# A change to a kernel

A Trainium2 kernel in raw Bass. Each change is traced through the code before it is run; then its result is given, and at the end why.

## The inputs

The reference program's inputs, by name, type and shape:

~~~text
x: float32 [16, 128, 256]
ctx_1024: float32 [16, 128, 128]
fside_BxSx2_0: float32 [16, 128, 2]
L0_attn_Wi: float32 [256, 256]
L0_attn_Wf: float32 [256, 256]
L0_attn_Wg: float32 [256, 256]
L0_attn_Wo: float32 [256, 256]
L0_attn_g_norm_weight: float32 [256]
L0_xattn_Wq: float32 [256, 256]
L0_xattn_Wkv: float32 [128, 512]
L0_xattn_Wout: float32 [256, 256]
L0_xattn_bout: float32 [256]
L0_ffn_w_gate: float32 [1024, 256]
L0_ffn_w_up: float32 [1024, 256]
L0_ffn_w_down: float32 [256, 1024]
~~~

## The kernel

This version passes the check below. Parts that the changes do not touch are left out, as marked.

~~~python
from contextlib import ExitStack
import concourse.bass as bass
from concourse import mybir
ALU = mybir.AluOpType
ACT = mybir.ActivationFunctionType
AX = mybir.AxisListType
F32 = mybir.dt.float32
F16 = mybir.dt.float16
P = 128
EPS = 1e-5
QMAX = 127.0
ROUND = 1536.0
def wait(eng, sem, value):
    if isinstance(value, int) and value <= 0:
        return
    eng.wait_ge(sem, value)
def skewed(eng, n, stages, step):
    def peeled(s):
        step(*[s - k if 0 <= s - k < n else None for k in range(stages)])
    for s in range(stages - 1):
        peeled(s)
    with eng.Fori(stages - 1, n) as s:
        step(*[s - k for k in range(stages)])
    for s in range(n, n + stages - 1):
        peeled(s)
def mixer_layer(nc, ctx, res, x, weights, gnw, B, S, D):
    G = 2
# ... lines 28 to 34 stand in the diff
        return ctx.enter_context(nc.sbuf_tensor(name, shape, dt))
    def sem(name):
        return ctx.enter_context(nc.semaphore(name))
    W = sb("W", [P, 4, DC, D])
    Wlow = sb("Wlow", [P, 4, DC, D], F16)
    Wter = sb("Wter", [P, 4, DC, D], F16)
    WT = sb("WT", [P, DC, 4, D], F16)
# ... lines 42 to 46 left out
    junk = sb("junk", [P, 3, G, D], F16)
# ... lines 48 to 50 left out
    U = sb("U", [P, G, D], F16); XT = sb("XT", [P, G, DC, P], F16)
# ... lines 52 to 56 left out
    t0 = sb("t0", [P, 8, G]); orms = sb("orms", [P, B]); oclip = sb("oclip", [P, B]); oinv = sb("oinv", [P, G])
    nmean_r = sb("nmean_r", [P, B]); wmean_q = sb("wmean_q", [P, 1])
    UO = sb("UO", [P, G, D], F16); OT = sb("OT", [P, G, DC, P], F16)
    Y = sb("Y", [P, B, D]); ysum = sb("ysum", [P, B]); nmean = sb("nmean", [P, B])
    yvar = sb("yvar", [P, B]); rstd = sb("rstd", [P, B]); t1 = sb("t1", [P, G])
    X1S = sb("X1S", [P, G, D]); X1T = sb("X1T", [P, G, DC, P])
# ... lines 63 to 73 left out
    Y_done = sem("Y_done"); mean_done = sem("mean_done"); var_done = sem("var_done"); t1_done = sem("t1_done")
    rstd_done = sem("rstd_done"); x1_done = sem("x1_done"); x1s_done = sem("x1s_done"); x1T_done = sem("x1T_done")
# ... lines 76 to 84 left out
    ps_y = psum[:, 7, :].rearrange("p (g d) -> p g d", g=G)
    ps_w = [psum16[:, 4 + c, :] for c in range(DC)]
    ps_tot = psum[:, 7, 0:4]
    def span(t):
        return slice(t * G, (t + 1) * G) if isinstance(t, int) else bass.ds(t * G, G)
# ... lines 90 to 95 left out
    with nc.Block() as block:
# ... lines 97 to 104 left out
        def _(pool):
# ... lines 106 to 113 left out
            nc.gpsimd.tensor_tensor(xr[:], xvar[:], K.mhalf[:], ALU.pow).then_inc(xr_done, 1)
            def step(f, m, b, c, d):
                if d is not None:
                    pool.wait_ge(var_done, d + 1)
                    nc.gpsimd.tensor_tensor(t1[:], yvar[:, span(d)], K.eps[:, 0:G], ALU.add).then_inc(t1_done, 1)
                    pool.wait_ge(t1_done, d + 1)
                    nc.gpsimd.tensor_tensor(rstd[:, span(d)], t1[:], K.mhalf[:, 0:G], ALU.pow).then_inc(rstd_done, 1)
                if b is not None:
# ... lines 122 to 125 left out
                    nc.gpsimd.tensor_tensor(t0[:, 1], t0[:, 0], K.eps[:, 0:G], ALU.add).then_inc(pool_chain, 1)
                    pool.wait_ge(pool_chain, n + 2)
                    nc.gpsimd.tensor_tensor(t0[:, 2], t0[:, 1], K.mhalf[:, 0:G], ALU.pow).then_inc(pool_chain, 1)
# ... lines 129 to 137 left out
                    nc.gpsimd.tensor_tensor(t0[:, 6], t0[:, 5], K.eps[:, 0:G], ALU.add).then_inc(orms_done, 1)
                    pool.wait_ge(orms_done, n + 2)
                    nc.gpsimd.tensor_tensor(t0[:, 7], t0[:, 6], K.mhalf[:, 0:G], ALU.pow).then_inc(orms_done, 1)
                    pool.wait_ge(orms_done, n + 3)
                    nc.gpsimd.tensor_tensor(orms[:, s], t0[:, 7], t0[:, 3], ALU.mult).then_inc(orms_done, 1)
                if c is not None:
                    pool.wait_ge(Y_done, c + 1)
# ... lines 145 to 150 stand in the diff
            act.preload_act_table_set("silu_and_others")
            for n in range(4):
                act.wait_ge(w_in[n], 16)
                act.activation(Wlow[:, n], W[:, n], ACT.Abs,
                               accum_out=wabs[:, n:n + 1]).then_inc(wabs_done, 1)
            for b in range(B):
                act.wait_ge(x_in[b // 4], 16)
                act.activation(GG[:, b, :], X[:, b, :], ACT.Square, scale=ROOT, accum_out=xsq[:, b:b + 1]).then_inc(xsq_done, 1)
            act.wait_ge(xsq_done, B)
            def step(f, m, b, c, d):
                if d is not None:
                    act.wait_ge(mean_done, d + 1)
                    wait(act, var_done, d)
                    for k in range(G):
                        ins = act.activation(junk[:, 0, k], tile(Y, d, k), ACT.Square, bias=nmean_r[:, one(d, k)], scale=ROOT,
                                             accum_out=yvar[:, one(d, k)])
                    ins.then_inc(var_done, 1)
# ... lines 168 to 200 left out
        def _(dve):
# ... lines 202 to 242 left out
            def step(f, m, b, c, d):
# ... lines 244 to 272 left out
                if c is not None:
                    dve.wait_ge(oT_done, c + 1)
                    wait(dve, y_done, c)
                    dve.tensor_scalar(OT[:], ps_ot, -ROUND, None, ALU.add).then_inc(OT_done, 1)
                if f is not None:
                    dve.wait_ge(xT_done, f + 1)
                    wait(dve, ifg_done, f)
                    dve.tensor_scalar(XT[:], ps_xt, -ROUND, None, ALU.add).then_inc(XT_done, 1)
                if m is not None:
# ... lines 282 to 284 left out
                    dve.scalar_tensor_tensor(out=flat(NI[:]), in0=flat(TF[:]), scalar=-1.0, in1=flat(SI[:]), op0=ALU.add,
                                             op1=ALU.mult).then_inc(ni_done, 1)
                if d is not None:
                    dve.wait_ge(rstd_done, d + 1)
                    wait(dve, x1_done, d)
                    wait(dve, x1T_done, d)
                    for k in range(G):
                        ins = dve.tensor_scalar(X1S[:, k], tile(Y, d, k), nmean[:, one(d, k)], rstd[:, one(d, k)],
                                                ALU.add, ALU.mult)
                    ins.then_inc(x1s_done, 1)
                if c is not None:
                    dve.wait_ge(y_done, c + 1)
                    for k in range(G):
                        ins = dve.scalar_tensor_tensor(out=tile(Y, c, k), in0=ps_y[:, k], scalar=do[:, one(c, k)],
# ... lines 299 to 307 stand in the diff
                    dve.wait_ge(ft_done, m + 1)
                    dve.wait_ge(niT_done, m + 1)
                    wait(dve, sh_done, m)
                    for k in range(GP):
                        ins = dve.tensor_tensor_scan(H2[:, k], FT[:, k], ps_ni[:, k], 0.0, ALU.mult, ALU.subtract)
                    ins.then_inc(scan_done, 1)
            skewed(dve, NG, 5, step)
        @block.tensor
        def _(pe):
            pe.wait_ge(consts, 1)
            pe.wait_ge(wabs_done, 4)
            pe.matmul(ps_tot, ones[:], wabs[:], start=True, stop=True).then_inc(wtot_done, 1)
            pe.wait_ge(consts, 3)
            pe.wait_ge(wter_done, 4)
            for c in range(DC):
                for n in range(4):
                    for o in range(DC):
                        ins = pe.transpose(ps_w[c][:, (n * DC + o) * P:(n * DC + o + 1) * P],
                                           Wter[:, n, o, c * P:(c + 1) * P], ident16[:])
# ... lines 327 to 329 left out
            def step(f, m, b, c, d):
# ... lines 331 to 415 left out
SHIFT_ROW = 32768.0
ROPE_BASE = 10000.0
def attention_tables(nc, ctx, res, ctx_in, pos, Wq, Wkv, Wout, bout, B, S, D, HD):
    WqS, WkvS, WoutS, boutS, qcos, qsin, kcos, ksin, exp_scale = res
# ... lines 420 to 423 left out
    def sb(name, shape, dt=F32):
        return ctx.enter_context(nc.sbuf_tensor(name, shape, dt))
    def sem(name):
        return ctx.enter_context(nc.semaphore(name))
# ... lines 428 to 434 left out
    wq_in = sem("wq_in"); wkv_in = sem("wkv_in"); wrest_in = sem("wrest_in"); pos_in = sem("pos_in"); ctx_in_sem = sem("ctx_in")
    big_done = sem("big_done"); bigall_done = sem("bigall_done"); step_done = sem("step_done")
    arg_done = sem("arg_done"); sin_done = sem("sin_done")
    with nc.Block() as block:
        @block.sync
        def _(sp):
            sp.dma_start(pos_all[:].rearrange("p (b a) -> p b a", a=PD), pos.rearrange("b s a -> s b a")).then_inc(pos_in, 16)
            sp.dma_start(WqS[:], Wq.rearrange("(c p) d -> p c d", p=P)).then_inc(wq_in, 16)
# ... lines 443 to 449 stand in the diff
            pool.wait_ge(big_done, 3)
            nc.gpsimd.partition_all_reduce(bigall[:], big[:], P, bass.bass_isa.ReduceOp.max).then_inc(bigall_done, 1)
        @block.vector
        def _(dve):
# ... lines 454 to 459 left out
            dve.tensor_scalar(arg[:, 1], arg[:, 0], HALF_PI, None, ALU.add).then_inc(step_done, 1)
            dve.wait_ge(step_done, NF + 1)
            dve.tensor_scalar(turns[:], arg[:], 1.0 / TWO_PI, ROUND32, ALU.mult, ALU.add).then_inc(step_done, 1)
            dve.wait_ge(step_done, NF + 2)
            dve.tensor_scalar(turns_i[:], turns[:], -ROUND32, None, ALU.add).then_inc(step_done, 1)
            dve.wait_ge(step_done, NF + 3)
            dve.scalar_tensor_tensor(out=arg1[:], in0=turns_i[:], scalar=-TWO_PI_HI, in1=arg[:], op0=ALU.mult,
                                     op1=ALU.add).then_inc(step_done, 1)
            dve.wait_ge(step_done, NF + 4)
            dve.scalar_tensor_tensor(out=arg2[:], in0=turns_i[:], scalar=TWO_PI_HI - TWO_PI, in1=arg1[:], op0=ALU.mult,
                                     op1=ALU.add).then_inc(step_done, 1)
# ... lines 471 to 473 left out
            dve.tensor_reduce(big[:, 0:1], WqS[:], AX.XY, ALU.max, apply_absolute_value=True).then_inc(big_done, 1)
            dve.wait_ge(wkv_in, 16)
            dve.tensor_reduce(big[:, 1:2], WkvS[:, 0:D], AX.X, ALU.max, apply_absolute_value=True).then_inc(big_done, 1)
# ... lines 477 to 485 left out
            dve.scalar_tensor_tensor(out=exp_scale[:], in0=sg[:, 0:1], scalar=float(HD) ** -0.5, in1=sg[:, 2:3],
# ... lines 487 to 493 left out
            for f, cos, sin in ((3, qcos, qsin), (4, kcos, ksin)):
# ... lines 495 to 498 left out
        @block.scalar
        def _(act):
            act.preload_act_table_set("silu_and_others")
# ... lines 502 to 514 stand in the diff
        return ctx.enter_context(nc.semaphore(name))
# ... lines 516 to 538 stand in the diff
    AT_done = sem("AT_done"); aT_done = sem("aT_done"); ATT_done = sem("ATT_done"); y_done = sem("y2_done")
    Y_done = sem("Y2_done"); mean_done = sem("mean2_done"); var_done = sem("var2_done"); t1_done = sem("t12_done")
    rstd_done = sem("rstd2_done")
# ... lines 542 to 550 stand in the diff
    ps_at = psum[:, 7, 0:D].rearrange("p (c q) -> p c q", q=P)
# ... lines 552 to 581 stand in the diff
            run(step)(sp)
        @block.gpsimd
        def _(pool):
            def heads(ap):
                return ap.rearrange("p (h a e) -> p h a e", a=NA, e=2)
            nc.gpsimd.memset(QA[:], 0.0)
            nc.gpsimd.memset(KA[:], 0.0).then_inc(filled, 1)
            for v in V:
                nc.gpsimd.memset(v[:], 0.0)
# ... lines 591 to 598 stand in the diff
                c = cos[:].rearrange("p (b a) -> p b a", a=NA)[:, t, :].unsqueeze(1).unsqueeze(3).broadcast_to([P, H, NA, 2])
                s = sin[:].rearrange("p (b a) -> p b a", a=2 * NA)[:, t, :].unsqueeze(1).broadcast_to([P, H, 2 * NA])
                s = s.rearrange("p h (a e) -> p h a e", e=2)
                nc.gpsimd.tensor_tensor(heads(a[:]), heads(x), c, ALU.mult)
                nc.gpsimd.tensor_tensor(heads(b[:])[:, :, :, 0], heads(x)[:, :, :, 1], s[:, :, :, 0], ALU.mult)
# ... lines 604 to 618 stand in the diff
                    pool.wait_ge(q1_done, t0 + 1)
# ... lines 620 to 839 stand in the diff
    DC, IC = D // P, I // P
    n_w = 3
    def sb(name, shape, dt=F32):
        return ctx.enter_context(nc.sbuf_tensor(name, shape, dt))
    def sem(name):
        return ctx.enter_context(nc.semaphore(name))
    raw = sb("raw", [P, n_w, IC * D])
    low = sb("low", [P, n_w, IC * D], F16)
    ter = sb("ter", [P, n_w, IC * D], F16)
    wabs = sb("fwabs", [P, n_w]); thr = sb("fthr", [P, n_w]); nthr = sb("fnthr", [P, n_w])
    w_in = [sem(f"fw_in{n}") for n in range(n_w)]
    abs_done = sem("abs_done"); tot_done = sem("tot_done"); mean_done = sem("fmean_done"); thr_done = sem("fthr_done")
    low_done = sem("low_done"); ter_done = sem("ter_done"); T_done = sem("T_done"); WT_done = sem("fWT_done")
    ps_t = [psum16[:, b, :] for b in range(2 * n_w)]
    ps_tot = psum[:, 7, 0:n_w]
    with nc.Block() as block:
        @block.sync
        def _(sp):
# ... lines 858 to 861 left out
        def _(act):
            act.preload_act_table_set("silu_and_others")
            for n in range(n_w):
                act.wait_ge(w_in[n], 16)
                act.activation(low[:, n], raw[:, n], ACT.Abs, accum_out=wabs[:, n:n + 1]).then_inc(abs_done, 1)
# ... lines 867 to 900 left out
def ffn_layer(nc, ctx, res, out, B, S, D, I):
    X2, FW, ident16, K, wmean, psum, psum16 = res
    DC, IC = D // P, I // P
# ... lines 904 to 907 left out
    def sb(name, shape, dt=F32):
        return ctx.enter_context(nc.sbuf_tensor(name, shape, dt))
    def sem(name):
        return ctx.enter_context(nc.semaphore(name))
# ... lines 912 to 915 left out
    t0 = sb("ft0", [P, 4]); hq = sb("hq", [P, B]); hs = sb("hs", [P, B])
    UH = sb("UH", [P, I], F16); HT = sb("HT", [P, IC, P], F16)
    Y = sb("FY", [P, B, D]); ysum = sb("fysum", [P, B]); nmean = sb("fnmean", [P, B]); yvar = sb("fyvar", [P, B])
    rstd = sb("frstd", [P, B]); nmean_r = sb("fnmean_r", [P, B]); t1 = sb("ft1", [P, 1]); junk = sb("fjunk", [P, D], F16)
# ... lines 920 to 925 left out
    mean_done = sem("fmean3_done"); var_done = sem("fvar_done"); t1_done = sem("ft1_done"); rstd_done = sem("frstd_done")
# ... lines 927 to 931 left out
    ps_y = psum[:, 6, 0:D]
    def col(t):
        return slice(t, t + 1) if isinstance(t, int) else bass.ds(t, 1)
    def par(t):
        return t % 2
    STAGES = 4
# ... lines 938 to 947 left out
    with nc.Block() as block:
# ... lines 949 to 955 left out
        def _(pool):
            def step(ph, t0_, t1_, t2, t3):
                if t3 is not None:
                    pool.wait_ge(var_done, t3 + 1)
                    nc.gpsimd.tensor_tensor(t1[:], yvar[:, col(t3)], K.eps[:, 0:1], ALU.add).then_inc(t1_done, 1)
                    pool.wait_ge(t1_done, t3 + 1)
                    nc.gpsimd.tensor_tensor(rstd[:, col(t3)], t1[:], K.mhalf[:, 0:1], ALU.pow).then_inc(rstd_done, 1)
                if t1_ is not None:
                    n = 4 * t1_
                    pool.wait_ge(habs_done, t1_ + 1)
                    nc.gpsimd.tensor_tensor(t0[:, 0:1], habs[:, col(t1_)], us[:, col(t1_)], ALU.mult).then_inc(chain, 1)
                    pool.wait_ge(chain, n + 1)
                    nc.gpsimd.tensor_tensor(t0[:, 1:2], t0[:, 0:1], K.inv_qmax[:, 0:1], ALU.mult).then_inc(chain, 1)
                    pool.wait_ge(chain, n + 2)
                    nc.gpsimd.tensor_tensor(t0[:, 2:3], t0[:, 1:2], K.eps[:, 0:1], ALU.add).then_inc(chain, 1)
                    pool.wait_ge(chain, n + 3)
                    nc.gpsimd.tensor_tensor(hs[:, col(t1_)], t0[:, 2:3], wmean[:, DOWN:DOWN + 1], ALU.mult)
                    nc.gpsimd.tensor_tensor(t0[:, 3:4], t0[:, 2:3], K.mone[:, 0:1], ALU.pow).then_inc(chain, 1)
                    pool.wait_ge(chain, n + 4)
                    nc.gpsimd.tensor_tensor(hq[:, col(t1_)], t0[:, 3:4], us[:, col(t1_)], ALU.mult).then_inc(hscale_done, 1)
                if t2 is not None:
                    pool.wait_ge(Y_done, t2 + 1)
                    nc.gpsimd.tensor_tensor(nmean[:, col(t2)], ysum[:, col(t2)], K.mean[:, 0:1], ALU.mult)
                    nc.gpsimd.tensor_tensor(nmean_r[:, col(t2)], ysum[:, col(t2)], K.mean_r[:, 0:1],
                                            ALU.mult).then_inc(mean_done, 1)
            run(pool, step)
        @block.scalar
        def _(act):
            act.preload_act_table_set("silu_and_others")
            def step(ph, t0_, t1_, t2, t3):
                if t3 is not None:
                    act.wait_ge(mean_done, t3 + 1)
                    wait(act, var_done, t3)
                    act.activation(junk[:], Y[:, t3, :], ACT.Square, bias=nmean_r[:, col(t3)], scale=D ** -0.5,
                                   accum_out=yvar[:, col(t3)]).then_inc(var_done, 1)
                if t1_ is not None:
                    act.wait_ge(gate_done, t1_ + 1)
                    wait(act, hh_done, t1_)
                    act.activation(SG[:], ps_gate.rearrange("p b c -> p (b c)"), ACT.Silu,
                                   scale=gs[:, col(t1_)]).then_inc(sg_done, 1)
                if t2 is not None:
                    act.wait_ge(hT_done, t2 + 1)
                    wait(act, y_done, t2)
                    act.activation(HT[:], ps_hT, ACT.Copy, bias=-ROUND).then_inc(HT_done, 1)
            run(act, step)
        @block.vector
        def _(dve):
# ... lines 1003 to 1012 left out
            def step(ph, t0_, t1_, t2, t3):
# ... lines 1014 to 1043 left out
        def _(pe):
            def step(ph, t0_, t1_, t2, t3):
                if t2 is not None:
                    pe.wait_ge(uh_done, t2 + 1)
                    wait(pe, HT_done, t2)
                    for c in range(IC):
                        ins = pe.transpose(ps_hT[:, c], UH[:, c * P:(c + 1) * P], ident16[:])
                    ins.then_inc(hT_done, 1)
                if t0_ is not None:
                    pe.wait_ge(u_done, t0_ + 1)
                    wait(pe, XT_done, t0_)
                    for c in range(DC):
                        ins = pe.transpose(ps_x[:, c], U[:, c * P:(c + 1) * P], ident16[:])
                    ins.then_inc(xT_done, 1)
                    pe.wait_ge(XT_done, t0_ + 1)
                    for psx, w, free, done in ((ps_gate, gateT, sg_done, gate_done), (ps_up, upT, hh_done, up_done)):
                        wait(pe, free, t0_)
                        for n in range(2):
                            for c in range(DC):
                                ins = pe.matmul(psx[:, n], XT[:, c], w[c][:, 512 * n:512 * n + 512],
                                                start=(c == 0), stop=(c == DC - 1))
                        ins.then_inc(done, 1)
                if t2 is not None:
                    pe.wait_ge(HT_done, t2 + 1)
                    wait(pe, Y_done, t2)
                    for c in range(IC):
                        ins = pe.matmul(ps_y, HT[:, c], downT[:, c], start=(c == 0), stop=(c == IC - 1))
                    ins.then_inc(y_done, 1)
            run(pe, step)
class Constants:
    def __init__(self, sb, width):
        self.mhalf = sb("mhalf", [P, width])
        self.mone = sb("mone", [P, width])
        self.eps = sb("eps", [P, width])
        self.mean = sb("mean_factor", [P, width])
        self.mean_r = sb("mean_r_factor", [P, width])
        self.inv_qmax = sb("inv_qmax", [P, width])
def decoder_layer(nc, x, ctx_in, pos, Wi, Wf, Wg, Wo, gnw, Wq, Wkv, Wout, bout, w_gate, w_up, w_down, out):
    B, S, D = x.shape
    H = 32
    HD = D // H
    I = w_gate.shape[0]
    assert S == P and ctx_in.shape[2] == P
    with ExitStack() as ctx:
        def sb(name, shape, dt=F32):
            return ctx.enter_context(nc.sbuf_tensor(name, shape, dt))
        X1 = sb("X1", [P, B, D]); X2 = sb("X2", [P, B, D]); QS = sb("QS", [P, B, D])
        ident = sb("ident", [P, P]); ident16 = sb("ident16", [P, P], F16); ones = sb("ones", [P, P])
# ... lines 1092 to 1098 stand in the diff
        psum = ctx.enter_context(nc.psum_tensor("psum", [P, 8, 512], F32))
        psum16 = psum[:].bitcast(F16)
        with ExitStack() as c:
            attention_tables(nc, c, (WqS, WkvS, WoutS, boutS, qcos, qsin, kcos, ksin, exp_scale), ctx_in, pos,
# ... lines 1103 to 1112 stand in the diff
        with ExitStack() as c:
            ffn_layer(nc, c, (X2, FW, ident16, K, wmean, psum, psum16), out, B, S, D, I)
_INS = ['x', 'ctx_1024', 'fside_BxSx2_0', 'L0_attn_Wi', 'L0_attn_Wf', 'L0_attn_Wg', 'L0_attn_Wo',
        'L0_attn_g_norm_weight', 'L0_xattn_Wq', 'L0_xattn_Wkv', 'L0_xattn_Wout', 'L0_xattn_bout',
# ... lines 1117 to 1133 left out
~~~

## The check

Each version is built for the chip and then run in the instruction-level simulator with its race detector on. The run must end, and the outputs must be finite and agree with the reference within bounds. A version can fail by a data race, a semaphore race, a deadlock, NaN or inf, wrong values, a read of memory that it has not written, or a refusal by the build. The simulator fills memory that was never written with NaN and refuses most reads of bytes that still belong to an earlier tile.

## Change 1, to the kernel above

~~~diff
--- before.py
+++ after.py
@@ -28,7 +28,7 @@
     NG = B // G
     DC = D // P
     GP = G * DC
-    X, X1, QS, ident, ident16, ones, K, psum, psum16, WqS, wmean = res
+    X, X1, QS, ident, ident16, ones, K, psum, psum16, WqS, boutS, wmean = res
     ROOT = D ** -0.5
     I_, F_, G_, O_ = range(4)
     def sb(name, shape, dt=F32):
@@ -145,6 +145,10 @@
                     nc.gpsimd.tensor_tensor(nmean[:, span(c)], ysum[:, span(c)], K.mean[:, 0:G], ALU.mult)
                     nc.gpsimd.tensor_tensor(nmean_r[:, span(c)], ysum[:, span(c)], K.mean_r[:, 0:G],
                                             ALU.mult).then_inc(mean_done, 1)
+                if d is not None:
+                    pool.wait_ge(x1s_done, d + 1)
+                    nc.gpsimd.tensor_tensor(X1[:, span(d), :], X1S[:], boutS[:].unsqueeze(1).broadcast_to([P, G, D]),
+                                            ALU.add).then_inc(x1_done, 1)
             skewed(pool, NG, 5, step)
         @block.scalar
         def _(act):
@@ -299,9 +303,6 @@
                                                        in1=tile(X, c, k), op0=ALU.mult, op1=ALU.add,
                                                        accum_out=ysum[:, one(c, k)])
                     ins.then_inc(Y_done, 1)
-                if d is not None:
-                    dve.wait_ge(x1s_done, d + 1)
-                    dve.tensor_copy(X1[:, span(d), :], X1S[:]).then_inc(x1_done, 1)
                 if m is not None:
                     dve.wait_ge(tfT_done, m + 1)
                     dve.tensor_scalar(FT[:], ps_tf, 0.5, 0.5, ALU.mult, ALU.add).then_inc(ft_done, 1)
@@ -443,7 +444,7 @@
             sp.dma_start(WkvS[:], Wkv).then_inc(wkv_in, 16)
             sp.dma_start(ctx_all[:], ctx_in.rearrange("b s d -> s b d")).then_inc(ctx_in_sem, 16)
             sp.dma_start(WoutS[:], Wout.rearrange("(c p) d -> p c d", p=P)).then_inc(wrest_in, 16)
-            sp.dma_start(boutS[:], bout.rearrange("(a d) -> a d", a=1)).then_inc(wrest_in, 16)
+            sp.dma_start(boutS[:], bout.rearrange("(a d) -> a d", a=1).broadcast_to([P, D])).then_inc(wrest_in, 16)
             sp.wait_ge(wrest_in, 16 * 2)
         @block.gpsimd
         def _(pool):
@@ -502,13 +503,14 @@
             act.wait_ge(arg_done, 1)
             act.activation(sc[:], arg3[:], ACT.Sin).then_inc(sin_done, 1)
 def attention_layer(nc, ctx, res, ctx_in, B, S, D, H, HD):
-    X1, X2, QS, ident, ident16, ones, K, psum, psum16, WkvS, WoutS, boutS, qcos, qsin, kcos, ksin, exp_scale = res
+    X1, X2, QS, ident, ident16, K, psum, psum16, WkvS, WoutS, qcos, qsin, kcos, ksin, exp_scale = res
     DC = D // P
     R = P // 4
     NT = H // 4
     NCH = 4
     HC = H // NCH
     NA = HD // 2
+    NB = 4
     def sb(name, shape, dt=F32):
         return ctx.enter_context(nc.sbuf_tensor(name, shape, dt))
     def sem(name):
@@ -516,23 +518,24 @@
     CS = [sb(f"CS{i}", [P, P]) for i in range(2)]
     CT = sb("CT", [P, P])
     KS = sb("KS", [P, D])
-    V = [sb(f"V{i}", [P, H, R]) for i in range(4)]
+    V = [sb(f"V{i}", [P, H, R]) for i in range(NB)]
     rqA = sb("rqA", [P, D]); rqB = sb("rqB", [P, D]); rkA = sb("rkA", [P, D]); rkB = sb("rkB", [P, D])
     RQ = sb("RQ", [P, D]); RK = sb("RK", [P, D])
     QA = sb("QA", [P, H, R], F16); KA = sb("KA", [P, H, R], F16)
-    QT = [sb(f"QT{i}", [P, NT, P], F16) for i in range(2)]
-    KT = [sb(f"KT{i}", [P, NT, 4, P], F16) for i in range(2)]
+    QT = [sb(f"QT{i}", [P, NT, P], F16) for i in range(NB)]
+    KT = [sb(f"KT{i}", [P, NT, 4, P], F16) for i in range(NB)]
     M = sb("M", [P, 4, NT]); MN = sb("MN", [P, 4, NT], F16); MT = sb("MT", [H, P], F16)
     PB = [sb(f"PB{i}", [P, 2, HC // 2, P]) for i in range(2)]
     PO = sb("PO", [P, NCH, P]); rs = sb("rs", [P, H]); AT = sb("AT", [P, H, HD]); ATT = sb("ATT", [P, DC, P])
     Y = sb("Y2", [P, B, D]); ysum = sb("y2sum", [P, B]); nmean = sb("n2mean", [P, B]); yvar = sb("y2var", [P, B])
     rstd = sb("r2std", [P, B]); nmean_r = sb("n2mean_r", [P, B]); t1 = sb("t12", [P, 1]); junk = sb("junk2", [P, D], F16)
-    filled = sem("filled")
+    filled = sem("filled"); KT_filled = sem("KT_filled")
     c_in = [sem(f"c_in{i}") for i in range(2)]
     cT_done = sem("cT_done"); CT_done = sem("CT_done"); kv_done = sem("kv_done"); K_done = sem("K_done"); V_done = sem("V_done")
     rq_prod = sem("rq_prod"); rq_done = sem("rq_done"); rk_prod = sem("rk_prod"); rk_done = sem("rk_done")
     q1_done = sem("q1_done"); k1_done = sem("k1_done"); q2_done = sem("q2_done"); k2_done = sem("k2_done")
-    kT_done = sem("kT_done"); qT_done = sem("qT_done"); KT_done = sem("KT_done"); QT_done = sem("QT_done")
+    kT_done = sem("kT_done"); qT_done = sem("qT_done"); QT_done = sem("QT_done")
+    KT_low_done = sem("KT_low_done"); KT_high_done = sem("KT_high_done")
     L_done = sem("L_done"); max_done = sem("max_done"); mn_done = sem("mn_done"); mT_done = sem("mT_done")
     MT_done = sem("MT_done"); shift_in = sem("shift_in"); LT_done = sem("LT_done"); exp_done = sem("exp_done")
     pv_done = sem("pv_done"); PO_done = sem("PO_done"); poT_done = sem("poT_done"); rs_done = sem("rs_done")
@@ -542,9 +545,9 @@
     ps_L = psum[:, 0:2, :].rearrange("p b (h k) -> p b h k", k=P)
     ps_P = psum[:, 2:4, :].rearrange("p b (h k) -> p b h k", k=P)
     ps_T = psum16[:, 4, :].rearrange("p (t k) -> p t k", k=P)
+    ps_m = psum16[0:H, 4, 0:P]
     ps_kv = psum[:, 5, :]
     ps_c = psum[:, 5, 0:P]
-    ps_m = psum16[0:H, 5, 0:P]
     ps_v = psum[:, 6, :].rearrange("p (n q) -> p n q", q=P)
     ps_po = psum[:, 7, :]
     ps_heads = psum[:, 7, :].rearrange("p (h r) -> p h r", r=R // 2)
@@ -552,30 +555,31 @@
     ps_y = psum[:, 7, 0:D]
     def col(t):
         return slice(t, t + 1) if isinstance(t, int) else bass.ds(t, 1)
-    STAGES = 5
+    STAGES = 6
+    FIRST = 2
     def run(step):
         def sched(eng):
             def at(s):
-                step(s % 4, *[s - k if 0 <= s - k < B else None for k in range(STAGES)])
-            for s in range(STAGES - 1):
+                step(s % NB, *[s - k if 0 <= s - k < B else None for k in range(STAGES)])
+            for s in range(FIRST * NB):
                 at(s)
-            with eng.Fori(1, B // 4) as turn:
-                for u in range(4):
-                    step(u, *[turn * 4 + (u - k) for k in range(STAGES)])
+            with eng.Fori(FIRST, B // NB) as turn:
+                for u in range(NB):
+                    step(u, *[turn * NB + (u - k) for k in range(STAGES)])
             for s in range(B, B + STAGES - 1):
                 at(s)
         return sched
     with nc.Block() as block:
         @block.sync
         def _(sp):
-            def step(ph, t0, t1_, t2, t3, t4):
+            def step(ph, t0, t1_, t2, t3, t4, t5):
                 if t0 is not None:
                     i = ph % 2
                     wait(sp, cT_done, t0 - 1)
                     sp.dma_start(CS[i][:], ctx_in[t0]).then_inc(c_in[i], 16)
-                if t1_ is not None:
-                    i = (ph - 1) % 2
-                    sp.wait_ge(MT_done, t1_ + 1)
+                if t3 is not None:
+                    i = (ph - 3) % NB
+                    sp.wait_ge(MT_done, t3 + 1)
                     for j in range(4):
                         sp.dma_start(QT[i][R * j + 3 * HD:R * j + 3 * HD + 1, :, :],
                                      MT[NT * j:NT * j + NT, :]).then_inc(shift_in, 16)
@@ -591,8 +595,6 @@
             pool.wait_ge(filled, 1)
             nc.gpsimd.memset(KA[:, :, 3 * HD:3 * HD + 1], SHIFT_ROW).then_inc(filled, 1)
             pool.wait_ge(filled, 2)
-            for kt in KT:
-                nc.gpsimd.memset(kt[:], 0.0).then_inc(filled, 1)
             for i, v in enumerate(V):
                 nc.gpsimd.memset(v[:].rearrange("p (g e) r -> p g (e r)", e=2)[:, :, HD:2 * R:R + R // 2], 1.0).then_inc(filled, 1)
             def rotate(x, cos, sin, t, a, b, r, prod, done):
@@ -604,15 +606,16 @@
                 nc.gpsimd.tensor_tensor(heads(b[:])[:, :, :, 1], heads(x)[:, :, :, 0], s[:, :, :, 1], ALU.mult).then_inc(prod, 1)
                 pool.wait_ge(prod, t + 1)
                 nc.gpsimd.tensor_tensor(r[:], a[:], b[:], ALU.add).then_inc(done, 1)
-            def step(ph, t0, t1_, t2, t3, t4):
-                if t4 is not None:
-                    pool.wait_ge(var_done, t4 + 1)
-                    nc.gpsimd.tensor_tensor(t1[:], yvar[:, col(t4)], K.eps[:, 0:1], ALU.add).then_inc(t1_done, 1)
-                    pool.wait_ge(t1_done, t4 + 1)
-                    nc.gpsimd.tensor_tensor(rstd[:, col(t4)], t1[:], K.mhalf[:, 0:1], ALU.pow).then_inc(rstd_done, 1)
+            def step(ph, t0, t1_, t2, t3, t4, t5):
                 if t0 is not None:
                     wait(pool, q2_done, t0)
                     rotate(QS[:, t0, :], qcos, qsin, t0, rqA, rqB, RQ, rq_prod, rq_done)
+                if t5 is not None:
+                    pool.wait_ge(var_done, t5 + 1)
+                    nc.gpsimd.tensor_tensor(t1[:], yvar[:, col(t5)], K.eps[:, 0:1], ALU.add).then_inc(t1_done, 1)
+                    pool.wait_ge(t1_done, t5 + 1)
+                    nc.gpsimd.tensor_tensor(rstd[:, col(t5)], t1[:], K.mhalf[:, 0:1], ALU.pow).then_inc(rstd_done, 1)
+                if t0 is not None:
                     pool.wait_ge(K_done, t0 + 1)
                     wait(pool, k2_done, t0)
                     rotate(KS[:], kcos, ksin, t0, rkA, rkB, RK, rk_prod, rk_done)
@@ -620,220 +623,230 @@
                     wait(pool, qT_done, t0)
                     nc.gpsimd.tensor_tensor(QA[:, :, 2 * HD:3 * HD], RQ[:].rearrange("p (h d) -> p h d", d=HD),
                                             QA[:, :, 0:HD], ALU.subtract).then_inc(q2_done, 1)
+                if t4 is not None:
+                    pool.wait_ge(Y_done, t4 + 1)
+                    nc.gpsimd.tensor_tensor(nmean[:, col(t4)], ysum[:, col(t4)], K.mean[:, 0:1], ALU.mult)
+                    nc.gpsimd.tensor_tensor(nmean_r[:, col(t4)], ysum[:, col(t4)], K.mean_r[:, 0:1],
+                                            ALU.mult).then_inc(mean_done, 1)
+                if t0 is not None:
                     pool.wait_ge(k1_done, t0 + 1)
                     wait(pool, kT_done, t0)
                     nc.gpsimd.tensor_tensor(KA[:, :, HD:2 * HD], RK[:].rearrange("p (h d) -> p h d", d=HD),
                                             KA[:, :, 0:HD], ALU.subtract).then_inc(k2_done, 1)
-                if t3 is not None:
-                    pool.wait_ge(Y_done, t3 + 1)
-                    nc.gpsimd.tensor_tensor(nmean[:, col(t3)], ysum[:, col(t3)], K.mean[:, 0:1], ALU.mult)
-                    nc.gpsimd.tensor_tensor(nmean_r[:, col(t3)], ysum[:, col(t3)], K.mean_r[:, 0:1],
-                                            ALU.mult).then_inc(mean_done, 1)
             run(step)(pool)
         @block.scalar
         def _(act):
             act.preload_act_table_set("exp_and_others")
-            act.wait_ge(filled, 8)
-            def step(ph, t0, t1_, t2, t3, t4):
+            act.wait_ge(filled, 2 + NB)
+            act.wait_ge(KT_filled, 1)
+            def step(ph, t0, t1_, t2, t3, t4, t5):
                 def exp(c):
-                    if t2 is None:
+                    if t3 is None:
                         return
-                    act.wait_ge(LT_done, NCH * t2 + c + 1)
-                    wait(act, pv_done, NCH * t2 + c - 1)
+                    act.wait_ge(LT_done, NCH * t3 + c + 1)
+                    wait(act, pv_done, NCH * t3 + c - 1)
                     act.activation(PB[c % 2][:], ps_P, ACT.Exp, scale=exp_scale[:, 0:1]).then_inc(exp_done, 1)
-                if t3 is not None:
-                    act.wait_ge(pv_done, NCH * t3 + NCH)
-                    wait(act, poT_done, t3)
+                if t4 is not None:
+                    act.wait_ge(pv_done, NCH * t4 + NCH)
+                    wait(act, poT_done, t4)
                     act.activation(PO[:], ps_v, ACT.Copy).then_inc(PO_done, 1)
                 if t0 is not None:
                     act.wait_ge(cT_done, t0 + 1)
                     wait(act, kv_done, t0)
                     act.activation(CT[:], ps_c, ACT.Copy).then_inc(CT_done, 1)
-                if t4 is not None:
-                    act.wait_ge(mean_done, t4 + 1)
-                    wait(act, var_done, t4)
-                    act.activation(junk[:], Y[:, t4, :], ACT.Square, bias=nmean_r[:, col(t4)], scale=D ** -0.5,
-                                   accum_out=yvar[:, col(t4)]).then_inc(var_done, 1)
+                if t5 is not None:
+                    act.wait_ge(mean_done, t5 + 1)
+                    wait(act, var_done, t5)
+                    act.activation(junk[:], Y[:, t5, :], ACT.Square, bias=nmean_r[:, col(t5)], scale=D ** -0.5,
+                                   accum_out=yvar[:, col(t5)]).then_inc(var_done, 1)
                 exp(0)
                 if t0 is not None:
                     act.wait_ge(kv_done, t0 + 1)
                     wait(act, rk_prod, t0)
                     act.activation(KS[:], ps_kv[:, 0:D], ACT.Copy).then_inc(K_done, 1)
-                    vt = V[ph % 4][:].rearrange("p (g e) r -> p g (e r)", e=2)
+                    vt = V[ph][:].rearrange("p (g e) r -> p g (e r)", e=2)
                     vs = ps_kv[:, D:2 * D].rearrange("p (g e d) -> p g e d", e=2, d=HD)
                     wait(act, pv_done, NCH * (t0 - 3))
                     act.activation(vt[:, :, 0:HD], vs[:, :, 0], ACT.Copy)
                     act.activation(vt[:, :, R + R // 2:R + R // 2 + HD], vs[:, :, 1], ACT.Copy).then_inc(V_done, 1)
                 exp(1)
-                if t3 is not None:
-                    act.wait_ge(aT_done, t3 + 1)
-                    wait(act, y_done, t3)
+                if t1_ is not None:
+                    act.wait_ge(kT_done, t1_ + 1)
+                    wait(act, LT_done, NCH * (t1_ - 3))
+                    for j in range(2, 4):
+                        ins = act.activation(KT[(ph - 1) % NB][R * j:R * j + R, :, j], ps_T[R * j:R * j + R], ACT.Copy)
+                    ins.then_inc(KT_high_done, 1)
+                exp(2)
+                if t4 is not None:
+                    act.wait_ge(aT_done, t4 + 1)
+                    wait(act, y_done, t4)
                     act.activation(ATT[:], ps_at, ACT.Copy).then_inc(ATT_done, 1)
-                exp(2)
                 exp(3)
-                if t0 is not None:
-                    act.wait_ge(kT_done, t0 + 1)
-                    wait(act, LT_done, NCH * (t0 - 1))
-                    for j in range(2, 4):
-                        ins = act.activation(KT[ph % 2][R * j:R * j + R, :, j], ps_T[R * j:R * j + R], ACT.Copy)
-                    ins.then_inc(KT_done, 1)
             run(step)(act)
         @block.vector
         def _(dve):
-            dve.wait_ge(filled, 8)
-            def step(ph, t0, t1_, t2, t3, t4):
+            for kt in KT:
+                ins = dve.memset(kt[:].rearrange("p n j q -> p (n j q)"), 0.0)
+            ins.then_inc(KT_filled, 1)
+            dve.wait_ge(KT_filled, 1)
+            dve.wait_ge(filled, 2 + NB)
+            def step(ph, t0, t1_, t2, t3, t4, t5):
                 def rowmax(c):
-                    if t1_ is None:
+                    if t2 is None:
                         return
-                    dve.wait_ge(L_done, NCH * t1_ + c + 1)
+                    dve.wait_ge(L_done, NCH * t2 + c + 1)
                     if c == 0:
-                        wait(dve, mn_done, t1_)
+                        wait(dve, mn_done, t2)
                     dve.tensor_reduce(M[:, :, 2 * c:2 * c + 2].rearrange("p j n -> p n j"), ps_L, AX.X,
                                       ALU.max).then_inc(max_done, 1)
                 rowmax(0)
-                if t3 is not None:
-                    dve.wait_ge(poT_done, t3 + 1)
-                    wait(dve, AT_done, t3)
+                if t1_ is not None:
+                    dve.wait_ge(qT_done, t1_ + 1)
+                    wait(dve, LT_done, NCH * (t1_ - 3))
+                    dve.tensor_copy(QT[(ph - 1) % NB][:], ps_T).then_inc(QT_done, 1)
+                if t4 is not None:
+                    dve.wait_ge(poT_done, t4 + 1)
+                    wait(dve, AT_done, t4)
                     dve.reciprocal(rs[:], ps_heads[:, :, HD]).then_inc(rs_done, 1)
-                    dve.wait_ge(rs_done, t3 + 1)
-                    wait(dve, aT_done, t3)
+                rowmax(1)
+                if t4 is not None:
+                    dve.wait_ge(rs_done, t4 + 1)
+                    wait(dve, aT_done, t4)
                     dve.tensor_tensor(AT[:], ps_heads[:, :, 0:HD], rs[:].unsqueeze(2).broadcast_to([P, H, HD]),
                                       ALU.mult).then_inc(AT_done, 1)
-                rowmax(1)
-                if t4 is not None:
-                    dve.wait_ge(rstd_done, t4 + 1)
-                    dve.tensor_scalar(X2[:, t4, :], Y[:, t4, :], nmean[:, col(t4)], rstd[:, col(t4)], ALU.add, ALU.mult)
+                if t5 is not None:
+                    dve.wait_ge(rstd_done, t5 + 1)
+                    dve.tensor_scalar(X2[:, t5, :], Y[:, t5, :], nmean[:, col(t5)], rstd[:, col(t5)], ALU.add, ALU.mult)
                 rowmax(2)
+                if t1_ is not None:
+                    dve.wait_ge(kT_done, t1_ + 1)
+                    for j in range(2):
+                        ins = dve.tensor_copy(KT[(ph - 1) % NB][R * j:R * j + R, :, j], ps_T[R * j:R * j + R])
+                    ins.then_inc(KT_low_done, 1)
                 if t0 is not None:
                     dve.wait_ge(rq_done, t0 + 1)
                     wait(dve, qT_done, t0)
                     dve.tensor_copy(QA[:, :, 0:2 * HD].rearrange("p h (r d) -> p h r d", r=2),
                                     RQ[:].rearrange("p (h d) -> p h d", d=HD).unsqueeze(2).broadcast_to([P, H, 2, HD])).then_inc(q1_done, 1)
                 rowmax(3)
-                if t1_ is not None:
-                    dve.wait_ge(max_done, NCH * t1_ + NCH)
-                    wait(dve, mT_done, t1_)
-                    dve.tensor_scalar(MN[:], M[:],
-                                      -1.0 / SHIFT_ROW, None, ALU.mult).then_inc(mn_done, 1)
-                if t3 is not None:
-                    dve.wait_ge(y_done, t3 + 1)
-                    dve.scalar_tensor_tensor(out=Y[:, t3, :], in0=ps_y, scalar=1.0, in1=X1[:, t3, :], op0=ALU.mult,
-                                             op1=ALU.add, accum_out=ysum[:, col(t3)]).then_inc(Y_done, 1)
+                if t2 is not None:
+                    dve.wait_ge(max_done, NCH * t2 + NCH)
+                    wait(dve, mT_done, t2)
+                    dve.tensor_scalar(MN[:], M[:], -1.0 / SHIFT_ROW, None, ALU.mult).then_inc(mn_done, 1)
+                if t4 is not None:
+                    dve.wait_ge(y_done, t4 + 1)
+                    dve.scalar_tensor_tensor(out=Y[:, t4, :], in0=ps_y, scalar=1.0, in1=X1[:, t4, :], op0=ALU.mult,
+                                             op1=ALU.add, accum_out=ysum[:, col(t4)]).then_inc(Y_done, 1)
                 if t0 is not None:
                     dve.wait_ge(rk_done, t0 + 1)
                     wait(dve, kT_done, t0)
                     ka = KA[:].rearrange("p h (r d) -> p h r d", d=HD)
                     dve.tensor_copy(ka[:, :, 0:3:2], RK[:].rearrange("p (h d) -> p h d", d=HD).unsqueeze(2)
                                     .broadcast_to([P, H, 2, HD])).then_inc(k1_done, 1)
-                if t1_ is not None:
-                    dve.wait_ge(mT_done, t1_ + 1)
-                    wait(dve, shift_in, 64 * t1_)
+                if t2 is not None:
+                    dve.wait_ge(mT_done, t2 + 1)
+                    wait(dve, shift_in, 64 * t2)
                     dve.tensor_copy(MT[:], ps_m).then_inc(MT_done, 1)
-                if t0 is not None:
-                    dve.wait_ge(kT_done, t0 + 1)
-                    wait(dve, LT_done, NCH * (t0 - 1))
-                    for j in range(2):
-                        ins = dve.tensor_copy(KT[ph % 2][R * j:R * j + R, :, j], ps_T[R * j:R * j + R])
-                    ins.then_inc(KT_done, 1)
-                    dve.wait_ge(qT_done, t0 + 1)
-                    dve.tensor_copy(QT[ph % 2][:], ps_T).then_inc(QT_done, 1)
             run(step)(dve)
         @block.tensor
         def _(pe):
-            def step(ph, t0, t1_, t2, t3, t4):
+            pe.wait_ge(filled, 2 + NB)
+            def step(ph, t0, t1_, t2, t3, t4, t5):
                 def logits(c):
-                    if t1_ is None:
+                    if t2 is None:
                         return
-                    i = (ph - 1) % 2
+                    i = (ph - 2) % NB
                     if c == 0:
-                        pe.wait_ge(QT_done, t1_ + 1)
-                        pe.wait_ge(KT_done, 2 * t1_ + 2)
-                    wait(pe, max_done, NCH * t1_ + c)
+                        pe.wait_ge(QT_done, t2 + 1)
+                        pe.wait_ge(KT_low_done, t2 + 1)
+                        pe.wait_ge(KT_high_done, t2 + 1)
+                    wait(pe, max_done, NCH * t2 + c)
                     for b in range(2):
                         n = 2 * c + b
                         ins = pe.matmul(ps_L[:, b], QT[i][:, n], KT[i][:, n], start=True, stop=True)
                     ins.then_inc(L_done, 1)
                 def logitsT(c):
-                    if t2 is None:
+                    if t3 is None:
                         return
-                    i = (ph - 2) % 2
+                    i = (ph - 3) % NB
                     if c == 0:
-                        pe.wait_ge(shift_in, 64 * t2 + 64)
-                    wait(pe, exp_done, NCH * t2 + c)
+                        pe.wait_ge(shift_in, 64 * t3 + 64)
+                    wait(pe, exp_done, NCH * t3 + c)
                     for b in range(2):
                         for j in range(4):
                             n = 2 * c + b
                             ins = pe.matmul(ps_P[:, b, j], KT[i][:, n, j], QT[i][:, n], start=True, stop=True)
                     ins.then_inc(LT_done, 1)
                 def values(c):
-                    if t2 is None:
+                    if t3 is None:
                         return
                     if c == 0:
-                        pe.wait_ge(V_done, t2 + 1)
-                        wait(pe, PO_done, t2)
-                    pe.wait_ge(exp_done, NCH * t2 + c + 1)
+                        pe.wait_ge(V_done, t3 + 1)
+                        wait(pe, PO_done, t3)
+                    pe.wait_ge(exp_done, NCH * t3 + c + 1)
                     for e in range(2):
                         for t in range(4):
-                            h = 8 * c + 2 * t + e
-                            ins = pe.matmul(ps_v[R * t:R * t + R, c], V[(ph - 2) % 4][:, h], PB[c % 2][:, t // 2, 2 * (t % 2) + e],
+                            h = HC * c + 2 * t + e
+                            ins = pe.matmul(ps_v[R * t:R * t + R, c], V[(ph - 3) % NB][:, h],
+                                            PB[c % 2][:, t // 2, 2 * (t % 2) + e],
                                             start=(e == 0), stop=(e == 1), tile_position=(0, R * t))
                     ins.then_inc(pv_done, 1)
                 logits(0)
                 if t0 is not None:
                     pe.wait_ge(c_in[ph % 2], 16 * (t0 // 2 + 1) if isinstance(t0, int) else (t0 + 2 - ph % 2) * 8)
                     wait(pe, V_done, t0)
-                    wait(pe, MT_done, t0 - 1)
                     pe.transpose(ps_c, CS[ph % 2][:], ident[:]).then_inc(cT_done, 1)
-                if t3 is not None:
-                    pe.wait_ge(PO_done, t3 + 1)
-                    wait(pe, Y_done, t3)
+                if t1_ is not None:
+                    pe.wait_ge(q2_done, t1_ + 1)
+                    wait(pe, MT_done, t1_ - 1)
+                    qa = QA[:].rearrange("p h r -> p (h r)")
+                    for n in range(NT):
+                        ins = pe.transpose(ps_T[:, n], qa[:, n * P:(n + 1) * P], ident16[:])
+                    ins.then_inc(qT_done, 1)
+                if t4 is not None:
+                    pe.wait_ge(PO_done, t4 + 1)
+                    wait(pe, Y_done, t4)
                     for n in range(NCH):
                         ins = pe.transpose(ps_po[:, n * P:(n + 1) * P], PO[:, n], ident[:])
                     ins.then_inc(poT_done, 1)
+                logitsT(0)
                 logits(1)
-                logitsT(0)
                 if t0 is not None:
                     pe.wait_ge(CT_done, t0 + 1)
                     pe.matmul(ps_kv, CT[:], WkvS[:], start=True, stop=True).then_inc(kv_done, 1)
+                logitsT(1)
+                if t1_ is not None:
+                    pe.wait_ge(k2_done, t1_ + 1)
+                    pe.wait_ge(QT_done, t1_ + 1)
+                    ka = KA[:].rearrange("p h r -> p (h r)")
+                    for n in range(NT):
+                        ins = pe.transpose(ps_T[:, n], ka[:, n * P:(n + 1) * P], ident16[:])
+                    ins.then_inc(kT_done, 1)
+                values(0)
                 logits(2)
-                logitsT(1)
-                if t3 is not None:
-                    pe.wait_ge(AT_done, t3 + 1)
+                logitsT(2)
+                values(1)
+                if t4 is not None:
+                    pe.wait_ge(AT_done, t4 + 1)
                     at = AT[:].rearrange("p h d -> p (h d)")
                     for n in range(DC):
                         ins = pe.transpose(ps_at[:, n], at[:, n * P:(n + 1) * P], ident[:])
                     ins.then_inc(aT_done, 1)
-                values(0)
                 logits(3)
-                logitsT(2)
-                values(1)
-                if t3 is not None:
-                    pe.wait_ge(ATT_done, t3 + 1)
-                    for n in range(DC):
-                        pe.matmul(ps_y, ATT[:, n], WoutS[:, n], start=(n == 0), stop=False)
-                    pe.matmul(ps_y, ones[0:1, :], boutS[:], start=False, stop=True).then_inc(y_done, 1)
-                if t1_ is not None:
-                    pe.wait_ge(mn_done, t1_ + 1)
-                    if t0 is not None:
-                        pe.wait_ge(V_done, t0 + 1)
-                    pe.transpose(ps_m, MN[:].rearrange("p j t -> p (j t)"), ident16[:]).then_inc(mT_done, 1)
                 logitsT(3)
                 values(2)
-                if t0 is not None:
-                    pe.wait_ge(k2_done, t0 + 1)
-                    wait(pe, QT_done, t0)
-                    ka = KA[:].rearrange("p h r -> p (h r)")
-                    for n in range(NT):
-                        ins = pe.transpose(ps_T[:, n], ka[:, n * P:(n + 1) * P], ident16[:])
-                    ins.then_inc(kT_done, 1)
+                if t4 is not None:
+                    pe.wait_ge(ATT_done, t4 + 1)
+                    for n in range(DC):
+                        ins = pe.matmul(ps_y, ATT[:, n], WoutS[:, n], start=(n == 0), stop=(n == DC - 1))
+                    ins.then_inc(y_done, 1)
+                if t2 is not None:
+                    pe.wait_ge(mn_done, t2 + 1)
+                    if t1_ is not None:
+                        pe.wait_ge(KT_low_done, t1_ + 1)
+                        pe.wait_ge(KT_high_done, t1_ + 1)
+                    pe.transpose(ps_m, MN[:].rearrange("p j t -> p (j t)"), ident16[:]).then_inc(mT_done, 1)
                 values(3)
-                if t0 is not None:
-                    pe.wait_ge(q2_done, t0 + 1)
-                    pe.wait_ge(KT_done, 2 * t0 + 2)
-                    qa = QA[:].rearrange("p h r -> p (h r)")
-                    for n in range(NT):
-                        ins = pe.transpose(ps_T[:, n], qa[:, n * P:(n + 1) * P], ident16[:])
-                    ins.then_inc(qT_done, 1)
             run(step)(pe)
 def ffn_weights(nc, ctx, res, w_gate, w_up, w_down, D, I):
     FW, wter, ident16, ones, wmean, psum, psum16 = res
@@ -1092,7 +1105,7 @@
         K = Constants(sb, B)
         wmean = sb("wmean", [P, 8])
         WqS = sb("WqS", [P, D // P, D]); WkvS = sb("WkvS", [P, 2 * D]); WoutS = sb("WoutS", [P, D // P, D])
-        boutS = sb("boutS", [1, D])
+        boutS = sb("boutS", [P, D])
         qcos = sb("qcos", [P, B * HD // 2]); qsin = sb("qsin", [P, B * HD]); kcos = sb("kcos", [P, B * HD // 2])
         ksin = sb("ksin", [P, B * HD]); exp_scale = sb("exp_scale", [P, 1])
         FW = sb("FW", [P, 6, I], F16)
@@ -1103,10 +1116,10 @@
                              Wq, Wkv, Wout, bout, B, S, D, HD)
         with ExitStack() as c:
             X = c.enter_context(nc.sbuf_tensor("X", [P, B, D], F32))
-            mixer_layer(nc, c, (X, X1, QS, ident, ident16, ones, K, psum, psum16, WqS, wmean), x,
+            mixer_layer(nc, c, (X, X1, QS, ident, ident16, ones, K, psum, psum16, WqS, boutS, wmean), x,
                         (Wi, Wf, Wg, Wo), gnw, B, S, D)
         with ExitStack() as c:
-            attention_layer(nc, c, (X1, X2, QS, ident, ident16, ones, K, psum, psum16, WkvS, WoutS, boutS,
+            attention_layer(nc, c, (X1, X2, QS, ident, ident16, K, psum, psum16, WkvS, WoutS,
                                     qcos, qsin, kcos, ksin, exp_scale), ctx_in, B, S, D, H, HD)
         with ExitStack() as c:
             ffn_weights(nc, c, (FW, None, ident16, ones, wmean, psum, psum16), w_gate, w_up, w_down, D, I)
~~~

### Trace

1. Hunks in diff order.
 - Mixer unpack gains `boutS`.
 - Pool gains a d-stage add: `X1S` + broadcast `boutS` into `X1`, `x1_done`. DVE loses its `X1S` copy and `x1s_done` wait.
 - The `bout` DMA broadcasts to `[P, D]`.
 - Attention: `NB = 4` for QT, KT and V; `KT_done` becomes `KT_low_done`/`KT_high_done`; new `KT_filled`; `ps_m` moves from bank 5 to bank 4.
 - `STAGES = 6`, `FIRST = 2`. sp, pool, act, dve and pe are re-staged, with `t0` load/kv, `t1_` transposes, `t2` logits, `t3` exp/values, `t4` output, `t5` norm.
 - The bias matmul is dropped, and `ones`/`boutS` leave the attention tuple.
 - `boutS` becomes `[P, D]`, and the call sites change.

2. Names and shapes. Mixer unpacks 12 names and the caller passes 12, both with `boutS` before `wmean`. Attention unpacks 15 and the caller passes 15. All five `step` functions take `ph` plus six. `boutS` is written for all 128 rows by a DMA counted in `sp.wait_ge(wrest_in, 16 * 2)`, in the tables block that runs before the mixer.

3. Mixer: can DVE overwrite `X1S` while Pool reads it? DVE still runs `wait(dve, x1_done, d)`, and Pool increments `x1_done` on the add. `wait(dve, x1T_done, d)` covers the transposing reader. Can Pool block? Its new `x1s_done` wait follows its `Y_done` wait, and DVE issues the X1S write before the Y write in the same step, so it is already met. X1S itself holds no bias, so the branch behind `x1T_done` is unchanged. The projection lines are not printed. The operands are SBUF fp32 and none is PSUM, which GpSimd may not touch.

4. Bias arithmetic. The Y op computes ps_y + X1, and X1 now carries bout. The matmul group is `start=(n == 0), stop=(n == DC - 1)`, with the increment on the last. The sum is equal up to rounding.

5. Space. QT and KT each gain two slots. With D=256 and H=32 that is 2·2 KiB + 2·8 KiB = 20 KiB per partition. The four `[P,B,D]` tensors take 4·B KiB. The rest of attention is about 81 KiB and the shared weights about 23 KiB. At B=16 the sum is near 168 KiB, against 208 usable. B=32 would have put the earlier version near 212 KiB, so the passing kernel points to a smaller B. B itself is 16: the inputs print `x` as [16, 128, 256], and `B, S, D = x.shape`.

6. Fill counts. Pool increments `filled` once for KA, once for SHIFT_ROW, and four times for the V ones: 6 = `2 + NB`. KT zeros come from DVE; the last of four memsets raises `KT_filled`, and act and dve both wait for 1 before writing KT.

7. Slot indices. At step s, ph = s%4. QT/KT writes use (ph-1)%4 for tile s-1, logits (ph-2)%4 for s-2, logitsT and the shift DMA (ph-3)%4 for s-3. V is written at ph and read at (ph-3)%4. All agree with tile%4. Loop trip turn=2, u=0 gives 8,7,6,5,4,3, and the peeled steps cover 0 to 7. The tail B to B+4 ends with t5=B-1.

8. Is a QT slot reused too early? Tile t+4 waits `LT_done` ≥ 4(t+1), that is, all logitsT of tile t. Those matmuls follow the logits of tile t on PE, whose matmuls complete in program order. KT low has no wait of its own, but DVE passed the same LT count at the QT copy earlier in that step. Act has its own wait. The V write waits `pv_done` 4(t0-3), the last use of that slot.

9. Bank 4 with `ps_m` added. The order per step is qT, QT copy, kT (waits `QT_done`), KT copies, ps_m (waits KT low and high when `t1_` exists), MT copy, next qT.
 - Does the next qT wait for the MT copy? At step s, `MT_done` ≥ t1-1 = s-2, which counts tiles 0..s-3; tile s-3 was handled at step s-1. This closes it.
 - At s=2, no mT ran in step 1 to wait for the KT copies of tile 0. `logits(0)` of tile 0, ahead of qT on PE, waits for both KT semaphores at 1.
 - At s=B+1 `t1_` is None. PE already waited for KT of B-1 at s=B. The MT read of B-2 is ordered because logitsT(0) waits `shift_in` 64(B-1), which sp feeds only after `MT_done` B-1.
 - The two KT copies read partitions 0-63 and 64-127. The Trainium skill's PSUM page states that different quadrants of a bank may be accessed together.

10. Other banks. Bank 5: ps_c waits `V_done`, and with ps_m gone the dropped MT wait is not needed. Bank 6: values(0) waits `PO_done` t3. Bank 7: poT waits `Y_done` t4, at waits `AT_done`, y waits `ATT_done`. Banks 0-3 keep their max and exp waits.

11. Shift row. The DMA for t3 follows `MT_done` t3+1, hence after all row maxima of that tile, so its logits have been read. MT for t2 waits `shift_in` 64·t2, so at most one tile's four DMAs are outstanding and 64·t3+64 cannot be met by another tile's increments.

12. Deadlock, steady step.
 - PE reaches kT needing k2 of the previous step and QT (DVE's second item), which needs qT, earlier on PE.
 - Act: exp0 needs logitsT(0), placed after poT (needs PO, first on act). KS/V needs kv, which needs CT. KT high needs kT, which is after logitsT(1) and exp0. exp2 needs logitsT(2) and values(0), both after kT and before aT. ATT needs aT, after AT. exp3 needs logitsT(3) and values(1), neither of which needs exp3.
 - DVE: X2 needs rstd, which Pool issues after only the q rotation; its var needs mean of the prior step. q1 needs rq. rowmax3 needs logits(3), after AT. Y needs ATT. k1 needs rk, from K_done. MT needs mT, needing MN and the KT copies, all earlier.
 - Pool: q2 needs q1; mean needs Y; k2 needs k1, after Y on DVE. This order matches DVE's.
 Every wait points to an earlier item, so no cycle closes.

13. Edges. At s=0 only t0 work runs; kT and qT counts of 0 are skipped. At s=1 q1 of tile 1 waits `qT_done` 1, and PE does qT of tile 0 in that step needing only q2 of step 0. In the tail, t0-only branches vanish on all engines together.

14. Forecast. No fault was found. The riskiest new access is `ps_m` sharing bank 4 with `ps_T`; it is closed by the KT_low/KT_high waits before mT and `wait(pe, MT_done, t1_ - 1)` before qT. The unprinted mixer lines leave some doubt. A pass is expected.

Verdict before the run: it passes the check (chance of passing: 88 in 100).

### Result

The version passed the check.

## Why change 1 passed

A near version failed with a semaphore race:

~~~text
SemaphoreRace: Pool (I-1541) waits for semaphore $171 filled >= 1, which can be met by Pool (I-1535) (incremented it to 1) and also by DVE (I-2599) (incremented it to 2): on hardware the wait may pass after either.
~~~

From that version to this one:

~~~diff
--- before.py
+++ after.py
@@ -530,5 +530,5 @@
     Y = sb("Y2", [P, B, D]); ysum = sb("y2sum", [P, B]); nmean = sb("n2mean", [P, B]); yvar = sb("y2var", [P, B])
     rstd = sb("r2std", [P, B]); nmean_r = sb("n2mean_r", [P, B]); t1 = sb("t12", [P, 1]); junk = sb("junk2", [P, D], F16)
-    filled = sem("filled")
+    filled = sem("filled"); KT_filled = sem("KT_filled")
     c_in = [sem(f"c_in{i}") for i in range(2)]
     cT_done = sem("cT_done"); CT_done = sem("CT_done"); kv_done = sem("kv_done"); K_done = sem("K_done"); V_done = sem("V_done")
@@ -639,4 +639,5 @@
             act.preload_act_table_set("exp_and_others")
             act.wait_ge(filled, 2 + NB)
+            act.wait_ge(KT_filled, 1)
             def step(ph, t0, t1_, t2, t3, t4, t5):
                 def exp(c):
@@ -687,6 +688,7 @@
             for kt in KT:
                 ins = dve.memset(kt[:].rearrange("p n j q -> p (n j q)"), 0.0)
-            ins.then_inc(filled, 1)
-            dve.wait_ge(filled, 3 + NB)
+            ins.then_inc(KT_filled, 1)
+            dve.wait_ge(KT_filled, 1)
+            dve.wait_ge(filled, 2 + NB)
             def step(ph, t0, t1_, t2, t3, t4, t5):
                 def rowmax(c):
@@ -749,5 +751,5 @@
         @block.tensor
         def _(pe):
-            pe.wait_ge(filled, 3 + NB)
+            pe.wait_ge(filled, 2 + NB)
             def step(ph, t0, t1_, t2, t3, t4, t5):
                 def logits(c):
~~~

The startup fills come from two engines. Pool zeroes `KA` with `.then_inc(filled, 1)`, waits `pool.wait_ge(filled, 1)`, writes `SHIFT_ROW`, waits `pool.wait_ge(filled, 2)`, then writes ones into the four V buffers. DVE now zeroes KT on its own, with no order against Pool.

In the near version DVE ended its memsets with `ins.then_inc(filled, 1)`. The message names the result: Pool's wait `filled >= 1` could be met by Pool I-1535 or by DVE I-2599. With the DVE increment arriving first, the wait would no longer prove that the KA zeros had landed. The total of `3 + NB`, for which DVE and PE waited, was sound; the intermediate value was not. Act waited there for `2 + NB`, one short of that total.

Here `ins.then_inc(KT_filled, 1)` leaves `filled` to Pool alone: 1, 2, then 3 to 6. So 1 means KA zeroed, 2 means SHIFT_ROW written, and `2 + NB` = 6 means all V ones written. KT readiness is a separate wait on act and dve. PE needs no `KT_filled` wait, because `logits(0)` waits `KT_low_done` and `KT_high_done`, raised after those engines passed theirs.

The deciding rule is the checker's, stated by the message: a wait must not be meetable by an increment that it did not count, unless that increment is ordered after the wait or after the increments that the wait counted.

On a chip. No chip run of this version is shown, and a pass in the simulator leaves that open.

The trace in hindsight. Step 6 decided it only in part: it recounted `filled` to 6 and saw `KT_filled` kept apart, but only tested totals. It never asked who else could meet Pool's waits for 1 and 2.

Step 3 is false for the last mixer trip: "Its new `x1s_done` wait follows its `Y_done` wait". There only d remains, c is None, and Pool makes no `Y_done` wait; the X1S write raises `x1s_done` after the `rstd` that Pool issued earlier.

The pass settles, for the build and simulator, that the tensors of step 5 fit. Step 3's remark on `x1T_done` readers rested on left-out lines.

To carry over. When a fill moves to another engine, check every intermediate wait on the shared semaphore, not just the final total: if the new engine's increment is ordered neither after those waits nor after the increments that they count, give it its own semaphore.
